# Startup input loads redistributed between the sync and scalar queues, with the first waits on them moved closer to their uses

A Trainium2 kernel in raw Bass, reviewed for correctness before it was run.

## The reference

~~~python
import numpy as np
import jax
import jax.numpy as jnp
def _softmax(x, axis=-1):
    return jax.nn.softmax(x, axis=axis)
def _gelu(x):
    return jax.nn.gelu(x, approximate=True)
def _silu(x):
    return jax.nn.silu(x)
def _sigmoid(x):
    return jax.nn.sigmoid(x)
def _layernorm(x, axis=-1, eps=1e-05):
    m = jnp.mean(x, axis=axis, keepdims=True)
    v = jnp.var(x, axis=axis, keepdims=True)
    return (x - m) / jnp.sqrt(v + eps)
def _scatter_add(tgt, idx, src, axis=0):
    return tgt.at[idx].add(src)
def _segment_sum(src, seg, n):
    return jax.ops.segment_sum(src, seg, n)
kernel_name = 'mk_vit_tower_d1_tok_img512_r4_1a7c7f'
def setup_inputs(seed: int=0):
    np.random.seed(seed)
    _w = jnp.asarray
    def _rec_inputs():
        import jax
        import jax.numpy as jnp
        _rk = jax.random.key(seed)
        x = -0.000392918 + 0.999932 * jax.random.normal(jax.random.fold_in(_rk, 1), (32, 1, 128, 128), jnp.float32)
        return x
    x = _rec_inputs()
    def _L0_tok_setup():
        import math
        import jax, jax.numpy as jnp
        import numpy as np
        PW = PH = 16
        EMB = 128
        HID = 128
        B, H, W = (64, 128, 128)
        L = H // PW * (W // PH)
        SIGMA_ZERO = 0.1
        def _f_noise(x):
            return jnp.sign(x) * jnp.sqrt(jnp.abs(x))
        def _noisy_linear(x, w, b, sw, sb, eps_in, eps_out):
            ei = _f_noise(eps_in)
            eo = _f_noise(eps_out)
            w_n = w + sw * (eo[:, None] * ei[None, :])
            b_n = b + sb * eo
            return x @ w_n.T + b_n
        def _unfold_patches(x):
            b = x.shape[0]
            p = x.reshape(b, H // PW, PW, W // PH, PH)
            p = p.transpose(0, 1, 3, 2, 4)
            return p.reshape(b, L, PW * PH)
        def _pos_encoding(x):
            pos = jnp.arange(L, dtype=jnp.float32)[:, None]
            div = jnp.exp(jnp.arange(0, EMB, 2, dtype=jnp.float32) * (-math.log(10000.0) / EMB))
            ang = pos * div
            pe = jnp.stack([jnp.sin(ang), jnp.cos(ang)], axis=-1).reshape(L, EMB)
            return x + pe[None, :, :]
        key = jax.random.key(seed)
        ks = jax.random.split(key, 12)
        in_f = PW * PH
        sig = SIGMA_ZERO / math.sqrt(in_f)
        bnd1 = 1.0 / math.sqrt(in_f)
        bnd3 = 1.0 / math.sqrt(HID)
        u = lambda k, shape, bnd: jax.random.uniform(k, shape, jnp.float32, -bnd, bnd)
        return {'inputs': jax.random.normal(ks[0], (B, 1, H, W), jnp.float32), 'W1_w': u(ks[1], (HID, in_f), bnd1), 'W1_b': u(ks[2], (HID,), bnd1), 'W1_sw': jnp.full((HID, in_f), sig, jnp.float32), 'W1_sb': jnp.full((HID,), sig, jnp.float32), 'W2_w': u(ks[3], (HID, in_f), bnd1), 'W2_b': u(ks[4], (HID,), bnd1), 'W2_sw': jnp.full((HID, in_f), sig, jnp.float32), 'W2_sb': jnp.full((HID,), sig, jnp.float32), 'W3_w': u(ks[5], (EMB, HID), bnd3), 'W3_b': u(ks[6], (EMB,), bnd3), 'eps_in1': jax.random.normal(ks[7], (in_f,), jnp.float32), 'eps_out1': jax.random.normal(ks[8], (HID,), jnp.float32), 'eps_in2': jax.random.normal(ks[9], (in_f,), jnp.float32), 'eps_out2': jax.random.normal(ks[10], (HID,), jnp.float32)}
    _L0_tok_all = _L0_tok_setup()
    _L0_tok_in = {k: v for k, v in _L0_tok_all.items() if k in ('W1_w', 'W1_b', 'W1_sw', 'W1_sb', 'W2_w', 'W2_b', 'W2_sw', 'W2_sb', 'W3_w', 'W3_b', 'eps_in1', 'eps_out1', 'eps_in2', 'eps_out2')}
    del _L0_tok_all
    def _L0_attn_setup():
        import jax, jax.numpy as jnp
        import numpy as np
        INNER_DIM = 64
        HEAD_NUM = 8
        D_MODEL = 128
        key = jax.random.key(seed)
        k1, k2, k3 = jax.random.split(key, 3)
        x = jax.random.normal(k1, (4, 512, D_MODEL), dtype=jnp.float32)
        kernel = jax.random.uniform(k2, (3 * HEAD_NUM, D_MODEL, INNER_DIM), dtype=jnp.float32, minval=-0.05, maxval=0.05)
        head_kernel = jax.random.uniform(k3, (INNER_DIM * HEAD_NUM, D_MODEL), dtype=jnp.float32, minval=-0.05, maxval=0.05)
        return {'x': x, 'kernel': kernel, 'head_kernel': head_kernel}
    _L0_attn_all = _L0_attn_setup()
    _L0_attn_in = {k: v for k, v in _L0_attn_all.items() if k in ('kernel', 'head_kernel')}
    del _L0_attn_all
    def _L0_ffn_setup():
        import jax, jax.numpy as jnp
        import numpy as np
        D = 128
        E = 8
        K = 2
        EXP = 4
        LN_EPS = 1e-05
        key = jax.random.key(seed)
        ks = jax.random.split(key, 8)
        B, T = (8, 512)
        Dh = D * EXP
        x = jax.random.normal(ks[0], (B, T, D), dtype=jnp.float32)
        ln_g = jnp.ones((D,), dtype=jnp.float32)
        ln_b = jnp.zeros((D,), dtype=jnp.float32)
        lim_r = np.sqrt(6.0 / (D + E)).astype(np.float32)
        w_r = jax.random.uniform(ks[1], (E, D), dtype=jnp.float32, minval=-lim_r, maxval=lim_r)
        b_r = jnp.zeros((E,), dtype=jnp.float32)
        lim1 = np.sqrt(6.0 / (D + Dh)).astype(np.float32)
        W1 = jax.random.uniform(ks[2], (E, D, Dh), dtype=jnp.float32, minval=-lim1, maxval=lim1)
        b1 = jnp.zeros((E, Dh), dtype=jnp.float32)
        W2 = jax.random.uniform(ks[3], (E, Dh, D), dtype=jnp.float32, minval=-lim1, maxval=lim1)
        b2 = jnp.zeros((E, D), dtype=jnp.float32)
        return {'x': x, 'ln_g': ln_g, 'ln_b': ln_b, 'w_r': w_r, 'b_r': b_r, 'W1': W1, 'b1': b1, 'W2': W2, 'b2': b2}
    _L0_ffn_all = _L0_ffn_setup()
    _L0_ffn_in = {k: v for k, v in _L0_ffn_all.items() if k in ('ln_g', 'ln_b', 'w_r', 'b_r', 'W1', 'b1', 'W2', 'b2')}
    del _L0_ffn_all
    return {'x': x, 'L0_tok_W1_w': _L0_tok_in['W1_w'], 'L0_tok_W1_b': _L0_tok_in['W1_b'], 'L0_tok_W1_sw': _L0_tok_in['W1_sw'], 'L0_tok_W1_sb': _L0_tok_in['W1_sb'], 'L0_tok_W2_w': _L0_tok_in['W2_w'], 'L0_tok_W2_b': _L0_tok_in['W2_b'], 'L0_tok_W2_sw': _L0_tok_in['W2_sw'], 'L0_tok_W2_sb': _L0_tok_in['W2_sb'], 'L0_tok_W3_w': _L0_tok_in['W3_w'], 'L0_tok_W3_b': _L0_tok_in['W3_b'], 'L0_tok_eps_in1': _L0_tok_in['eps_in1'], 'L0_tok_eps_out1': _L0_tok_in['eps_out1'], 'L0_tok_eps_in2': _L0_tok_in['eps_in2'], 'L0_tok_eps_out2': _L0_tok_in['eps_out2'], 'L0_attn_kernel': _L0_attn_in['kernel'], 'L0_attn_head_kernel': _L0_attn_in['head_kernel'], 'L0_ffn_ln_g': _L0_ffn_in['ln_g'], 'L0_ffn_ln_b': _L0_ffn_in['ln_b'], 'L0_ffn_w_r': _L0_ffn_in['w_r'], 'L0_ffn_b_r': _L0_ffn_in['b_r'], 'L0_ffn_W1': _L0_ffn_in['W1'], 'L0_ffn_b1': _L0_ffn_in['b1'], 'L0_ffn_W2': _L0_ffn_in['W2'], 'L0_ffn_b2': _L0_ffn_in['b2']}
def reference(x, L0_tok_W1_w, L0_tok_W1_b, L0_tok_W1_sw, L0_tok_W1_sb, L0_tok_W2_w, L0_tok_W2_b, L0_tok_W2_sw, L0_tok_W2_sb, L0_tok_W3_w, L0_tok_W3_b, L0_tok_eps_in1, L0_tok_eps_out1, L0_tok_eps_in2, L0_tok_eps_out2, L0_attn_kernel, L0_attn_head_kernel, L0_ffn_ln_g, L0_ffn_ln_b, L0_ffn_w_r, L0_ffn_b_r, L0_ffn_W1, L0_ffn_b1, L0_ffn_W2, L0_ffn_b2):
    import jax
    import jax.numpy as jnp
    def _L0_tok_ref(inputs, W1_w, W1_b, W1_sw, W1_sb, W2_w, W2_b, W2_sw, W2_sb, W3_w, W3_b, eps_in1, eps_out1, eps_in2, eps_out2):
        import math
        import jax, jax.numpy as jnp
        import numpy as np
        PW = PH = 16
        EMB = 128
        HID = 128
        B, H, W = (64, 128, 128)
        L = H // PW * (W // PH)
        SIGMA_ZERO = 0.1
        def _f_noise(x):
            return jnp.sign(x) * jnp.sqrt(jnp.abs(x))
        def _noisy_linear(x, w, b, sw, sb, eps_in, eps_out):
            ei = _f_noise(eps_in)
            eo = _f_noise(eps_out)
            w_n = w + sw * (eo[:, None] * ei[None, :])
            b_n = b + sb * eo
            return x @ w_n.T + b_n
        def _unfold_patches(x):
            b = x.shape[0]
            p = x.reshape(b, H // PW, PW, W // PH, PH)
            p = p.transpose(0, 1, 3, 2, 4)
            return p.reshape(b, L, PW * PH)
        def _pos_encoding(x):
            pos = jnp.arange(L, dtype=jnp.float32)[:, None]
            div = jnp.exp(jnp.arange(0, EMB, 2, dtype=jnp.float32) * (-math.log(10000.0) / EMB))
            ang = pos * div
            pe = jnp.stack([jnp.sin(ang), jnp.cos(ang)], axis=-1).reshape(L, EMB)
            return x + pe[None, :, :]
        x = _unfold_patches(inputs)
        g = _noisy_linear(x, W1_w, W1_b, W1_sw, W1_sb, eps_in1, eps_out1)
        x_gate = g * jnp.tanh(jax.nn.softplus(g))
        x_inner = _noisy_linear(x, W2_w, W2_b, W2_sw, W2_sb, eps_in2, eps_out2)
        x = x_gate * x_inner
        x = x @ W3_w.T + W3_b
        return _pos_encoding(x)
    def _L0_attn_ref(x, kernel, head_kernel):
        import jax, jax.numpy as jnp
        import numpy as np
        INNER_DIM = 64
        HEAD_NUM = 8
        D_MODEL = 128
        H, K = (HEAD_NUM, INNER_DIM)
        w = kernel.reshape(H, 3, kernel.shape[1], K)
        wq, wk, wv = (w[:, 0], w[:, 1], w[:, 2])
        q = jnp.einsum('bsd,hdk->bhsk', x, wq)
        k = jnp.einsum('bsd,hdk->bhsk', x, wk)
        v = jnp.einsum('bsd,hdk->bhsk', x, wv)
        scores = jnp.einsum('bhsk,bhtk->bhst', q, k) / jnp.sqrt(jnp.asarray(K, x.dtype))
        probs = jax.nn.softmax(scores, axis=-1)
        o = jnp.einsum('bhst,bhtk->bhsk', probs, v)
        B, _, S, _ = o.shape
        concated = jnp.transpose(o, (0, 2, 1, 3)).reshape(B, S, H * K)
        return jnp.einsum('bse,ed->bsd', concated, head_kernel)
    def _L0_ffn_ref(x, ln_g, ln_b, w_r, b_r, W1, b1, W2, b2):
        import jax, jax.numpy as jnp
        import numpy as np
        D = 128
        E = 8
        K = 2
        EXP = 4
        LN_EPS = 1e-05
        B, T, d = x.shape
        mu = jnp.mean(x, axis=-1, keepdims=True)
        var = jnp.mean(jnp.square(x - mu), axis=-1, keepdims=True)
        h = (x - mu) * jax.lax.rsqrt(var + LN_EPS) * ln_g + ln_b
        logits = jnp.einsum('btd,ed->bte', h, w_r) + b_r
        topk_vals, topk_idx = jax.lax.top_k(logits, K)
        gates = jax.nn.softmax(topk_vals, axis=-1)
        hf = h.reshape(B * T, d)
        hid = jax.nn.gelu(jnp.einsum('nd,edf->nef', hf, W1) + b1, approximate=False)
        expert_stack = jnp.einsum('nef,efd->ned', hid, W2) + b2
        idx_flat = topk_idx.reshape(B * T, K)
        gates_flat = gates.reshape(B * T, K)
        gathered = jnp.take_along_axis(expert_stack, idx_flat[:, :, None], axis=1)
        mixed = jnp.sum(gathered * gates_flat[:, :, None], axis=1).reshape(B, T, d)
        return x + mixed
    h = _L0_tok_ref(x, L0_tok_W1_w, L0_tok_W1_b, L0_tok_W1_sw, L0_tok_W1_sb, L0_tok_W2_w, L0_tok_W2_b, L0_tok_W2_sw, L0_tok_W2_sb, L0_tok_W3_w, L0_tok_W3_b, L0_tok_eps_in1, L0_tok_eps_out1, L0_tok_eps_in2, L0_tok_eps_out2)
    h = h + _L0_attn_ref(_layernorm(h, axis=-1), L0_attn_kernel, L0_attn_head_kernel)
    h = h + _L0_ffn_ref(_layernorm(h, axis=-1), L0_ffn_ln_g, L0_ffn_ln_b, L0_ffn_w_r, L0_ffn_b_r, L0_ffn_W1, L0_ffn_b1, L0_ffn_W2, L0_ffn_b2)
    return h
_drawn_inputs = setup_inputs
def setup_inputs(seed=0):
    import zlib
    import numpy as np
    out = dict(_drawn_inputs(seed))
    spreads = {'L0_tok_W1_sw': (0.0062500000931322575, 0.6),
     'L0_tok_W1_sb': (0.0062500000931322575, 0.6),
     'L0_tok_W2_sw': (0.0062500000931322575, 0.6),
     'L0_tok_W2_sb': (0.0062500000931322575, 0.6),
     'L0_ffn_ln_g': (1.0, 0.2),
     'L0_ffn_ln_b': (0.0, 0.1),
     'L0_ffn_b_r': (0.0, 0.303),
     'L0_ffn_b1': (0.0, 0.1),
     'L0_ffn_b2': (0.0, 0.1)}
    factors = {'L0_tok_W1_b': 3.312, 'L0_tok_W2_b': 3.449}
    for name, (base, spread) in spreads.items():
        noise = np.random.default_rng([zlib.crc32(name.encode()), seed]).standard_normal(out[name].shape)
        drawn = base * np.exp(spread * noise) if base else spread * noise
        out[name] = jnp.asarray(drawn.astype(out[name].dtype))
    for name, factor in factors.items():
        out[name] = (out[name] * factor).astype(out[name].dtype)
    return out
~~~

## The kernel before

This version passed the check below.

Parts that the change does not touch are left out, as marked.

~~~python
from contextlib import ExitStack
import concourse.bass as bass
from concourse import mybir
F32 = mybir.dt.float32
BF16 = mybir.dt.bfloat16
I32 = mybir.dt.int32
U32 = mybir.dt.uint32
ALU = mybir.AluOpType
ACT = mybir.ActivationFunctionType
AX_X = mybir.AxisListType.X
P = 128
IMAGES, SIDE, PATCH = 32, 128, 16
L = (SIDE // PATCH) ** 2
D = 128
PIX = PATCH * PATCH
NTOK = IMAGES * L
HEADS, HD = 8, 64
PAIRS = HEADS // 2
EXPERTS, HID = 8, 512
FC = HID // P
GROUP = 256
GROUPS = NTOK // GROUP
TILES = GROUP // P
IPG = GROUP // L
IPT = P // L
BANK = 512
EPS = 1e-5
ROWLEN = D + 1
EXPERT_TILE = 256
TAIL = 2 * GROUP + EXPERT_TILE
REGION = NTOK + TAIL
IDLE_ROWS = EXPERTS * REGION
TAIL_ROWS = EXPERTS * TAIL
C_IDENT = 0
C_UPPER = C_IDENT + P
C_POS = C_UPPER + P
C_IOTA = C_POS + D
C_EBASE = C_IOTA + TILES * EXPERTS
C_DEST = C_EBASE + TILES * EXPERTS
C_STEP = C_DEST + 2 * TILES
C_FULL = C_STEP + EXPERTS
C_BASE = C_FULL + EXPERTS
C_LOWER = C_BASE + EXPERTS
C_TAIL = C_LOWER + EXPERTS * EXPERTS
TAIL_R = TAIL // P
C_END = C_TAIL + EXPERTS * TAIL_R
T_W = 0
T_SW = T_W + 2 * 2 * P
T_EI = T_SW + 2 * 2 * P
T_VEC = T_EI + 4
T_W3 = T_VEC + 6
T_ROUTER = T_W3 + P
T_B1 = T_ROUTER + EXPERTS
T_END = T_B1 + EXPERTS * FC
R_EO = 0
R_B3 = R_EO + 2 * P
R_G = R_B3 + D
R_B = R_G + D
R_BR = R_B + D
R_B2 = R_BR + EXPERTS
R_END = R_B2 + EXPERTS * D
def constants():
# ... lines 63 to 71 left out
    table = np.stack([np.sin(angle), np.cos(angle)], axis=-1).reshape(L, D)
    c[:, C_POS:C_POS + D] = np.concatenate([table] * IPT)
    c[:, C_IOTA:C_EBASE] = np.tile(np.arange(EXPERTS), TILES)
    c[:, C_EBASE:C_DEST] = np.tile(np.arange(EXPERTS) * REGION, TILES)
    for k in range(2):
        for i in range(TILES):
            c[:, C_DEST + k * TILES + i] = p + i * P + k * NTOK
    c[:, C_STEP:C_FULL] = np.arange(EXPERTS) * EXPERT_TILE
    c[:, C_FULL:C_BASE] = np.arange(1, EXPERTS + 1) * EXPERT_TILE
    c[:, C_BASE:C_LOWER] = np.arange(EXPERTS) * REGION - IDLE_ROWS
    c[:, C_LOWER:C_TAIL] = (np.arange(EXPERTS)[None, :] <= np.arange(EXPERTS)[:, None]).reshape(-1)
    for e in range(EXPERTS):
        for r in range(TAIL_R):
            c[:, C_TAIL + TAIL_R * e + r] = 2 * NTOK + e * TAIL + TAIL_R * p + r
    return c
def vit_tower(nc, patches, small, rows, attn, E_W1, E_W2, consts, out):
    rows_dram = nc.dram_tensor("expert_rows", [IDLE_ROWS + EXPERTS * EXPERT_TILE, ROWLEN], F32, kind="Internal").ap()
    mixed_dram = nc.dram_tensor("chosen_rows", [2 * NTOK + TAIL_ROWS, D], F32, kind="Internal").ap()
    ctx = ExitStack()
    with ctx:
        def sb(name, shape, dt=F32):
            return ctx.enter_context(nc.sbuf_tensor(name, shape, dt))
        def sem(name):
            return ctx.enter_context(nc.semaphore(name))
        cst = sb("cst", [P, C_END])
        ident = cst[:, C_IDENT:C_IDENT + P]
        upper = sb("upper", [P, P], BF16)
        ones = sb("ones", [P, P], BF16)
        sm = sb("sm", [P, T_END])
        row = sb("row", [P, R_END])
        w_tokT = sm[:, T_W:T_SW].rearrange("p (n k h) -> p n k h", n=2, k=2)
        sw_tokT = sm[:, T_SW:T_EI].rearrange("p (n k h) -> p n k h", n=2, k=2)
        w3T = sm[:, T_W3:T_ROUTER]
        wrT = sm[:, T_ROUTER:T_B1]
        g_row, b_row, br_row = row[:, R_G:R_B], row[:, R_B:R_BR], row[:, R_BR:R_B2]
        b2_row = row[:, R_B2:R_END].rearrange("p (e d) -> p e d", e=EXPERTS)
        ei_abs = sb("ei_abs", [P, 4])
        ei_sgn = sb("ei_sgn", [P, 4])
# ... lines 110 to 118 left out
        bias_tok = sb("bias_tok", [P, 2])
        pos_b3 = sb("pos_b3", [P, D])
        at = sb("at", [P, 4, PAIRS, D])
        wqT, wkT, wo = at[:, 0], at[:, 1], at[:, 3]
# ... lines 123 to 126 left out
        tail = sb("tail", [P, EXPERTS, TAIL_R, ROWLEN])
        xT = sb("xT", [P, 2, NTOK])
        gpre = sb("gpre", [P, GROUP])
        gclip = sb("gclip", [P, GROUP])
# ... lines 131 to 177 left out
        topf = sb("topf", [P, TILES, 2])
        diff = sb("diff", [P, NTOK // P])
        ediff = sb("ediff", [P, NTOK // P])
        eone = sb("eone", [P, NTOK // P])
        onehot = sb("onehot", [P, 2, TILES, EXPERTS])
        picks = sb("picks", [P, TILES, EXPERTS], BF16)
# ... lines 184 to 187 left out
        slot = sb("slot", [P, 2 * TILES], U32)
        gates = sb("gates", [P, 2, NTOK // P])
        cnt = sb("cnt", [P, 2, EXPERTS])
        over = sb("over", [P, EXPERTS, EXPERTS])
# ... lines 192 to 204 left out
        ye = [sb(f"ye{h}", [P, D]) for h in range(2)]
        first = sb("first", [P, NTOK // P, D])
        second = sb("second", [P, NTOK // P, D])
        ps = ctx.enter_context(nc.psum_tensor("ps", [P, 8, BANK], F32))
        S_BANK, V_BANK, PT_BANK, O_BANK, Z_BANK, N_BANK = 0, 2, 3, 4, 5, 7
        VALUES_BANKS = (V_BANK, O_BANK)
        ROUTER_BANK, ROWS_BANK = PT_BANK, S_BANK + 1
        HID_BANKS = (0, 1, 5, 6)
        names = """cst_in vec_in small_in w3_in eo_in rows_in attn_in x_in0 x_in1 x_in2 ew_in noise_a noise_step w_noise
            bias_ready posb bf_ready run0 tail_ready qkT_p qkTs
            embed_p gpre_ready up_ready clip_ready exp_ready num_ready den_ready log_ready rec_ready fac_step
            gu_ready gnu_ready mT_ready w3_p ln1_step ln1_ln ln1_guess xn_ready xnT_p xnT_ready
# ... lines 217 to 222 left out
        def wait(eng, name, g, per=1, k=0):
            if isinstance(g, int) and g < 0:
                return
            eng.wait_ge(s[name], g * per + k + 1)
# ... lines 227 to 244 left out
        def apart(eng):
            eng.sem_inc(s["passed"])
        def g_is(g, n):
            return isinstance(g, int) and g == n
        def g_is_last(g):
            return g_is(g, GROUPS - 1)
        FIRST_STEP, LOOP_FROM, LOOP_TO, LAST_STEP = -3, 2, GROUPS - 3, GROUPS - 1
        def rows_at(g):
# ... lines 253 to 256 left out
        def has(g):
            return not isinstance(g, int) or 0 <= g < GROUPS
        def all_steps(eng, step):
            for g in range(FIRST_STEP, LOOP_FROM):
                step(g)
            with eng.Fori(LOOP_FROM, LOOP_TO) as g:
                step(g)
            for g in range(LOOP_TO, LAST_STEP + 1):
                step(g)
        def h_at(g):
            return h_all[:, g, :, :] if isinstance(g, int) else \
                h_all[:].rearrange("p g i d -> p (g i) d")[:, bass.ds(g * TILES, TILES), :]
        def h_tile(g, i):
            return h_all[:, g, i, :] if isinstance(g, int) else \
                h_all[:].rearrange("p g i d -> p (g i d)")[:, bass.ds(g * (TILES * D) + i * D, D)]
        MIX, MIX_DVE = 4, 3
        def h_and_norm(t):
            return h_all[:, t // TILES, t % TILES, :]
        def ring_at(j):
            return ring[:].rearrange("p j h c -> p (j h) c")[:, bass.ds((j % 2) * 2, 2), :]
        def z_src(q):
            return ps[:, Z_BANK + (q + 1) % 2, :].rearrange("p (h b t) -> p h b t", h=2, b=IPG)
        def z_dst(q):
            return zs[:, :, 2 * q:2 * q + 2, :].rearrange("p b h t -> p h b t")
        block = ctx.enter_context(nc.Block())
        @block.sync
        def _(sp):
            sp.dma_start(sm[:, T_EI:T_W3], small[:, T_EI:T_W3]).then_inc(s["vec_in"], 16)
            sp.dma_start(sm[:, T_W:T_EI], small[:, T_W:T_EI]).then_inc(s["small_in"], 16)
            sp.dma_start(row[:, R_EO:R_B3], rows[R_EO:R_B3].partition_broadcast(P)).then_inc(s["eo_in"], 16)
            sp.dma_start(sm[:, T_W3:T_END], small[:, T_W3:T_END]).then_inc(s["w3_in"], 16)
            sp.dma_start(at[:].rearrange("p a b c -> p (a b c)"), attn).then_inc(s["attn_in"], 16)
            sp.dma_start(row[:, R_B3:R_END], rows[R_B3:R_END].partition_broadcast(P)).then_inc(s["rows_in"], 16)
            sp.wait_ge(s["x_in2"], 16)
            sp.dma_start(ew1[:].rearrange("p e f -> p (e f)"), E_W1).then_inc(s["ew_in"], 16)
            sp.dma_start(ew2[:].rearrange("p e c d -> p (e c d)"), E_W2).then_inc(s["ew_in"], 16)
            sp.wait_ge(s["tail_ready"], 2)
            sp.dma_start(rows_dram[IDLE_ROWS:IDLE_ROWS + EXPERT_TILE, :].rearrange("(p r) c -> p r c", p=P),
                         tail[:, 0, 0:EXPERT_TILE // P, :]).then_inc(s["idle_out"], 16)
            sp.wait_ge(s["fill_step"], 2)
            for e in range(EXPERTS):
                n = sp.value_load(fill[0:1, e:e + 1], min_val=0, max_val=NTOK)
                dst = rows_dram[bass.ds(n + e * REGION, TAIL), :]
                sp.dma_start(dst.rearrange("(p r) c -> p r c", r=TAIL_R), tail[:, e, :, :])\
                    .then_inc(s["tail_out"], 16)
            def load_step(j, at_row, load_entries):
                sp.wait_ge(s["ring_free"], j + 1)
                apart(sp)
                sp.dma_start(ring_at(j), rows_dram[bass.ds(at_row, EXPERT_TILE), :].rearrange("(h p) c -> p h c", p=P))\
                    .then_inc(s["xe_in"], 16)
                load_entries()
                sp.wait_ge(s["xe_in"], (j + 1) * 16)
                apart(sp)
            def entries(n):
                if n % EXPERTS == 0:
                    sp.wait_ge(s["work_ready"], n // EXPERTS + 1)
                return entry(sp, n, 2, 0, IDLE_ROWS), entry(sp, n, 1, 1, EXPERTS), entry(sp, n, 0, 1, 6 * EXPERTS)
            total, (first_row, c, end) = 0, entries(0)
# ... lines 315 to 330 left out
            for h in range(2):
                sp.wait_ge(s[f"y_out{h}"], (total + 1) * 16)
            mv_ = mixed_dram[0:2 * NTOK, :].rearrange("(k t p) d -> k p t d", k=2, p=P)
            for q in range(NTOK // P // MIX):
                cols = slice(MIX * q, MIX * q + MIX)
                sp.dma_start(first[:, cols, :], mv_[0][:, cols, :]).then_inc(s[f"fin_in{q}"], 16)
                sp.dma_start(second[:, cols, :], mv_[1][:, cols, :]).then_inc(s[f"fin_in{q}"], 16)
            ov = out.rearrange("a l d -> (a l) d").rearrange("(t p) d -> p t d", p=P)
            for q in range(NTOK // P // MIX):
                cols = slice(MIX * q, MIX * q + MIX)
                sp.wait_ge(s["mix_step"], 2 * MIX_DVE * (q + 1))
                sp.wait_ge(s["mix_step_p"], 2 * (q + 1))
                sp.dma_start(ov[:, cols, :], first[:, cols, :]).then_inc(s["out_done"], 16)
            sp.wait_ge(s["out_done"], 16 * (NTOK // P // MIX))
        @block.gpsimd
        def _(pool):
            pool.memset(ones[:], 1.0).then_inc(s["bf_ready"], 1)
            pool.memset(run[:], 0.0).then_inc(s["run0"], 1)
            pool.memset(tail[:], 0.0).then_inc(s["tail_ready"], 1)
            pool.wait_ge(s["cst_in"], 16)
            pool.wait_ge(s["tail_ready"], 1)
            pool.tensor_copy(tail[:, :, :, D], cst[:, C_TAIL:C_END].rearrange("p (e r) -> p e r", e=EXPERTS))\
                .then_inc(s["tail_ready"], 1)
            pool.tensor_copy(dest[:].rearrange("p k i -> p (k i)"), cst[:, C_DEST:C_STEP])\
                .then_inc(s["send_step"], 1)
            pool.wait_ge(s["rows_in"], 16)
            pool.wait_ge(s["tail_ready"], 2)
            for h in range(2):
                pool.dma_start(mixed_dram[2 * NTOK + h * P:2 * NTOK + (h + 1) * P, :], tail[:, 0, 0, 0:D])\
                    .then_inc(s[f"y_out{h}"], 16)
            def probabilities(g, i):
                wait(pool, "e_ready", g, TILES, i)
                wait(pool, "soft_rec", g, TILES, i)
                wait(pool, "pt_p", g - 1, TILES, i)
                pool.tensor_tensor(prob[:, i, :, :], sx[:, i, :, :],
                                   srec[:, i, :].unsqueeze(2).broadcast_to([P, HEADS, L]), ALU.mult)\
                    .then_inc(s["prob_ready"], 1)
            def rows_to_send(g):
                wait(pool, "hh_ready", g, TILES, 1)
                pool.tensor_tensor(hg[:], hh[:], g_row.unsqueeze(1).broadcast_to([P, TILES, D]), ALU.mult)\
                    .then_inc(s["send_step"], 1)
                if not (isinstance(g, int) and g == 0):
                    pool.wait_ge(s["scattered"], g * (32 * TILES))
                wait(pool, "hft_p", g - 1)
                pool.wait_ge(s["send_step"], g * 4 + 1)
                apart(pool)
                for k in range(2):
                    pool.tensor_copy(send[k][:, :, D], dest[:, k, :]).then_inc(s["send_step"], 1)
                pool.wait_ge(s["send_step"], g * 4 + 2)
                pool.tensor_tensor(send[0][:, :, 0:D], hg[:], b_row.unsqueeze(1).broadcast_to([P, TILES, D]),
                                   ALU.add).then_inc(s["send_ready"], 1)
                pool.wait_ge(s["send_step"], g * 4 + 4)
                apart(pool)
                pool.tensor_scalar(dest[:], dest[:], float(GROUP), None, ALU.add).then_inc(s["send_step"], 1)
            def scatter(g):
                wait(pool, "slot_ready", g)
                wait(pool, "send_ready", g, 2, 1)
                pool.wait_ge(s["send_step"], g * 4 + 5)
                apart(pool)
                if isinstance(g, int) and g == GROUPS - 2:
                    pool.wait_ge(s["tail_out"], 16 * EXPERTS)
                for n in range(2 * TILES - 1):
                    scatter_tile(n)
            def scatter_tile(n):
# ... lines 395 to 426 left out
                    pool.indirect_dma_start(
                        mixed_dram, bass.IndirectOffsetOnAxis(ap=idx_now[h][:, 0:1], axis=0),
                        ye[h][:], None).then_inc(s[f"y_out{h}"], 16)
                load_end()
            def last_rows(n):
                if n == 0:
                    rows_to_send(GROUPS - 1)
                if n == 3:
                    wait(pool, "slot_ready", GROUPS - 1)
                    wait(pool, "send_ready", GROUPS - 1, 2, 1)
                if n in (3, 4):
                    for tile in range(TILES):
                        scatter_tile((n - 3) * TILES + tile)
            expert_steps(pool, results, last_rows)
            pool.wait_ge(s["hy_ready"], GROUPS * TILES)
            for q in range(NTOK // P // MIX):
                t = MIX * q + MIX_DVE
                pool.wait_ge(s["scaled"], 2 * q + 2)
                pool.tensor_tensor(first[:, t, :], first[:, t, :], h_and_norm(t), ALU.add)\
                    .then_inc(s["mix_step_p"], 1)
                pool.wait_ge(s["mix_step_p"], 2 * q + 1)
                pool.tensor_tensor(first[:, t, :], first[:, t, :], second[:, t, :], ALU.add)\
                    .then_inc(s["mix_step_p"], 1)
        @block.scalar
        def _(act):
            for n, (a, b) in enumerate(((0, GROUP), (GROUP, 4 * GROUP), (4 * GROUP, NTOK))):
                act.dma_start(xT[:, :, a:b], patches[:, :, a:b]).then_inc(s[f"x_in{n}"], 16)
                if n == 0:
                    act.dma_start(cst[:], consts).then_inc(s["cst_in"], 16)
            act.preload_act_table(ACT.Sqrt)
            act.wait_ge(s["vec_in"], 16)
            ei_in = sm[:, T_EI:T_VEC]
            ec_in = sm[:, T_VEC + 4:T_VEC + 6]
            act.activation(ei_abs[:], ei_in, ACT.Abs).then_inc(s["noise_a"], 1)
            act.activation(ei_sgn[:], ei_in, ACT.Sign).then_inc(s["noise_a"], 1)
            act.activation(ec_abs[:], ec_in, ACT.Abs).then_inc(s["noise_a"], 1)
            act.activation(ec_sgn[:], ec_in, ACT.Sign).then_inc(s["noise_a"], 1)
            act.wait_ge(s["noise_a"], 4)
            act.activation(ei_abs[:], ei_abs[:], ACT.Sqrt).then_inc(s["noise_a"], 1)
            act.activation(ec_abs[:], ec_abs[:], ACT.Sqrt).then_inc(s["noise_a"], 1)
            act.wait_ge(s["eo_in"], 16)
            eo_in = row[:, R_EO:R_B3].rearrange("p (n h) -> p n h", n=2)
            act.activation(eo_abs[:], eo_in, ACT.Abs).then_inc(s["noise_a"], 1)
            act.activation(eo_sgn[:], eo_in, ACT.Sign).then_inc(s["noise_a"], 1)
            act.wait_ge(s["noise_a"], 8)
            act.activation(eo_abs[:], eo_abs[:], ACT.Sqrt).then_inc(s["noise_a"], 1)
            act.preload_act_table_set("natural_log_exp_and_others")
            def qk_products_out():
                act.wait_ge(s["qkT_p"], 1)
                for par in range(2):
                    act.activation(qkT[:, par::2, :], ps[:, 2 + par, :].rearrange("p (a d) -> p a d", d=D), ACT.Copy,
                                   scale=HD ** -0.5).then_inc(s["qkTs"], 1)
            def linears_out(g):
                wait(act, "embed_p", g)
# ... lines 481 to 549 left out
            def step(g):
# ... lines 551 to 579 left out
                if has(g + 3):
                    gate_guess(g + 3)
                if g_is(g, FIRST_STEP + 1):
                    qk_products_out()
                if has(g - 1):
# ... lines 585 to 595 left out
            act.preload_act_table(ACT.Gelu)
            act.wait_ge(s["w3_in"], 16)
            def hidden(e, j, load_end):
                for f in range(FC):
# ... lines 600 to 614 left out
            act.wait_ge(s["gate_step"], 3)
            for q in range(NTOK // P // MIX):
                t = MIX * q + MIX_DVE
                act.wait_ge(s[f"fin_in{q}"], 32)
                for k, chosen in enumerate((first, second)):
                    act.activation(chosen[:, t, :], chosen[:, t, :], ACT.Copy, scale=gates[:, k, t:t + 1])\
                        .then_inc(s["scaled"], 1)
        @block.vector
        def _(dve):
            dve.wait_ge(s["noise_a"], 6)
            dve.tensor_tensor(ei[:], ei_abs[:], ei_sgn[:], ALU.mult).then_inc(s["noise_step"], 1)
            dve.tensor_tensor(ec[:], ec_abs[:], ec_sgn[:], ALU.mult).then_inc(s["noise_step"], 1)
            dve.wait_ge(s["noise_step"], 2)
            dve.tensor_tensor(bias_t[:], sm[:, T_VEC + 2:T_VEC + 4], ec[:], ALU.mult).then_inc(s["noise_step"], 1)
            dve.wait_ge(s["noise_step"], 3)
            dve.tensor_tensor(bias_tok[:], bias_t[:], sm[:, T_VEC:T_VEC + 2], ALU.add).then_inc(s["bias_ready"], 1)
            dve.wait_ge(s["noise_a"], 9)
            dve.tensor_tensor(eo[:], eo_abs[:], eo_sgn[:], ALU.mult).then_inc(s["noise_step"], 1)
            dve.wait_ge(s["noise_step"], 4)
            dve.wait_ge(s["small_in"], 16)
            for n in range(2):
                for k in range(2):
                    dve.scalar_tensor_tensor(noise[:, n, k, :], eo[:, n, :], ei[:, 2 * n + k:2 * n + k + 1],
                                             sw_tokT[:, n, k, :], ALU.mult, ALU.mult).then_inc(s["noise_step"], 1)
            dve.wait_ge(s["noise_step"], 8)
            dve.tensor_tensor(w_tokT, w_tokT, noise[:], ALU.add).then_inc(s["w_noise"], 1)
            dve.wait_ge(s["cst_in"], 16)
            dve.tensor_copy(upper[:], cst[:, C_UPPER:C_UPPER + P]).then_inc(s["bf_ready"], 1)
            dve.wait_ge(s["rows_in"], 16)
            dve.tensor_tensor(pos_b3[:], cst[:, C_POS:C_POS + D], row[:, R_B3:R_G], ALU.add).then_inc(s["posb"], 1)
            dve.wait_ge(s["run0"], 1)
            def newton(name, g, per, k, ve, r, n, to):
                dve.scalar_tensor_tensor(n, r, -0.5, r, ALU.mult, ALU.mult).then_inc(s[name], 1)
                wait(dve, name, g, per, k)
                dve.tensor_tensor(n, n, ve, ALU.mult).then_inc(s[name], 1)
                wait(dve, name, g, per, k + 1)
                dve.scalar_tensor_tensor(to, n, 1.5, r, ALU.add, ALU.mult).then_inc(s[name], 1)
                wait(dve, name, g, per, k + 2)
            def gate_clip(g):
                wait(dve, "gpre_ready", g)
                dve.tensor_scalar(gclip[:], gpre[:], 20.0, None, ALU.min).then_inc(s["clip_ready"], 1)
            def gate_fraction(g):
                wait(dve, "exp_ready", g)
                dve.scalar_tensor_tensor(gnum[:], gexp[:], 2.0, gexp[:], ALU.add, ALU.mult).then_inc(s["num_ready"], 1)
                wait(dve, "num_ready", g)
                dve.tensor_scalar(gden[:], gnum[:], 2.0, None, ALU.add).then_inc(s["den_ready"], 1)
            def gated(g):
                wait(dve, "rec_ready", g)
                dve.scalar_tensor_tensor(gleft[:], gden[:], -1.0, grec[:], ALU.mult, ALU.mult)\
                    .then_inc(s["fac_step"], 1)
                wait(dve, "fac_step", g, 2, 0)
                dve.scalar_tensor_tensor(gfac[:], gleft[:], 2.0, grec[:], ALU.add, ALU.mult)\
                    .then_inc(s["fac_step"], 1)
                wait(dve, "fac_step", g, 2, 1)
                wait(dve, "gnu_ready", g)
                wait(dve, "w3_p", g - 1)
                dve.tensor_tensor(mT[:], gfac[:], gnu[:], ALU.mult).then_inc(s["mT_ready"], 1)
            def token_norm(g):
                wait(dve, "w3_p", g)
                if isinstance(g, int) and g == 0:
                    dve.wait_ge(s["posb"], 1)
                h0 = h_at(g)
                dve.tensor_tensor(h0, ps[:, N_BANK, 0:GROUP].rearrange("p (i d) -> p i d", i=TILES),
                                  pos_b3[:].unsqueeze(1).broadcast_to([P, TILES, D]), ALU.add)\
                    .then_inc(s["ln1_step"], 1)
                wait(dve, "ln1_step", g, LN1, 0)
                for i in range(TILES):
                    dve.bn_stats(st1[:, i, :], h_tile(g, i)).then_inc(s["ln1_step"], 1)
                for i in range(TILES):
                    wait(dve, "ln1_step", g, LN1, 1 + i)
                    apart(dve)
                    dve.bn_aggr(mv1[:, i, :], st1[:, i, :]).then_inc(s["ln1_step"], 1)
                wait(dve, "ln1_step", g, LN1, 4)
                dve.tensor_scalar(ve1[:], mv1[:, :, 1], EPS, None, ALU.add).then_inc(s["ln1_step"], 1)
            def token_norm_out(g):
                wait(dve, "ln1_guess", g)
                newton("ln1_step", g, LN1, 6, ve1[:], r1[:], n1[:], rstd1[:])
                wait(dve, "xnT_p", g - 1)
                for i in range(TILES):
                    ins = dve.tensor_scalar(xn[:, i, :], h_tile(g, i), mv1[:, i, 0:1], rstd1[:, i:i + 1],
                                            ALU.subtract, ALU.mult)
                    ins.then_inc(s["xn_ready"], 1)
            def soft_a(g, i):
                wait(dve, "s_p", g, TILES, i)
                sc = ps[:, S_BANK + i, :].rearrange("p (h t) -> p h t", h=HEADS)
                dve.tensor_reduce(smax[:, i, :], sc, AX_X, ALU.max).then_inc(s["soft_max"], 1)
# ... lines 701 to 734 left out
            def route_a(g):
# ... lines 736 to 751 left out
                done(6)
                iota = cst[:, C_IOTA:C_EBASE].rearrange("p (i e) -> p i e", i=TILES)
                for k in range(2):
                    dve.tensor_tensor(onehot[:, k], iota, topf[:, :, k].unsqueeze(2).broadcast_to([P, TILES, EXPERTS]),
# ... lines 756 to 764 left out
            def route_b(g):
# ... lines 766 to 768 left out
                dve.tensor_tensor(slot8[:], router_at(g, 32, TILES * EXPERTS).rearrange("p (i e) -> p i e", i=TILES),
                                  cst[:, C_EBASE:C_DEST].rearrange("p (i e) -> p i e", i=TILES), ALU.add)\
                    .then_inc(s["route_step"], 1)
                done(13)
# ... lines 773 to 776 left out
                done(15)
                if not (isinstance(g, int) and g == 0):
                    dve.wait_ge(s["scattered"], g * (32 * TILES))
                dve.tensor_copy(slot[:], slotf[:].rearrange("p k i -> p (k i)")).then_inc(s["slot_ready"], 1)
            def diff_at(g):
                return diff[:, g * TILES:(g + 1) * TILES] if isinstance(g, int) else \
                    diff[:, bass.ds(g * TILES, TILES)]
            def step(g):
# ... lines 785 to 810 left out
                if has(g - 1):
                    route_b(g - 1)
                if isinstance(g, int) and g == GROUPS - 2:
                    dve.wait_ge(s["fill_p"], 1)
                    dve.tensor_copy(cnt[:, 0], router_at(g - 1, 64, EXPERTS)).then_inc(s["fill_step"], 1)
                    dve.wait_ge(s["fill_step"], 1)
                    dve.tensor_copy(fill[:], cnt[:, 0]).then_inc(s["fill_step"], 1)
            lower = cst[:, C_LOWER:C_TAIL].rearrange("p (a b) -> p a b", a=EXPERTS)
            def by_expert(v):
                return v.unsqueeze(1).broadcast_to([P, EXPERTS, EXPERTS])
            def full_steps():
# ... lines 822 to 824 left out
                dve.tensor_tensor(over[:], cnt[:, 0].unsqueeze(2).broadcast_to([P, EXPERTS, EXPERTS]),
                                  by_expert(cst[:, C_FULL:C_BASE]), ALU.is_ge).then_inc(s["full_step"], 1)
                done(2)
                dve.tensor_reduce(steps[:, 0], over[:], AX_X, ALU.add).then_inc(s["full_step"], 1)
# ... lines 829 to 831 left out
                dve.tensor_scalar(work_f[:, 0, 1, :], steps[:, 0], 1.0, None, ALU.max).then_inc(s["full_step"], 1)
                dve.scalar_tensor_tensor(rel[:], steps[:, 0], 1.0, cst[:, C_BASE:C_LOWER], ALU.min, ALU.mult)\
                    .then_inc(s["full_step"], 1)
                done(4)
# ... lines 836 to 841 left out
            def rest_steps():
# ... lines 843 to 847 left out
                dve.tensor_tensor(over[:], cnt[:, 1].unsqueeze(2).broadcast_to([P, EXPERTS, EXPERTS]),
                                  by_expert(cst[:, C_STEP:C_FULL]), ALU.is_gt).then_inc(s["rest_step"], 1)
                done(2)
                dve.tensor_reduce(rel[:], over[:], AX_X, ALU.add).then_inc(s["rest_step"], 1)
# ... lines 852 to 857 left out
                dve.scalar_tensor_tensor(work_f[:, 1, 2, :], steps[:, 0], float(EXPERT_TILE),
                                         cst[:, C_EBASE:C_EBASE + EXPERTS], ALU.mult, ALU.add)\
                    .then_inc(s["rest_step"], 1)
                done(5)
# ... lines 862 to 923 left out
            dve.wait_ge(s["gate_step"], 3)
            for q in range(NTOK // P // MIX):
                tiles = range(MIX * q, MIX * q + MIX_DVE)
                dve.wait_ge(s[f"fin_in{q}"], 32)
                for t in tiles:
                    dve.scalar_tensor_tensor(first[:, t, :], first[:, t, :], gates[:, 0, t:t + 1], h_and_norm(t),
                                             ALU.mult, ALU.add).then_inc(s["mix_step"], 1)
                for n, t in enumerate(tiles):
                    dve.wait_ge(s["mix_step"], 2 * MIX_DVE * q + n + 1)
                    dve.scalar_tensor_tensor(first[:, t, :], second[:, t, :], gates[:, 1, t:t + 1],
                                             first[:, t, :], ALU.mult, ALU.add).then_inc(s["mix_step"], 1)
        @block.tensor
        def _(pe):
            def qk_products():
                pe.wait_ge(s["attn_in"], 16)
                for h in range(HEADS):
                    a, par = h // 2, h % 2
                    r = slice(par * HD, par * HD + HD)
                    last = pe.matmul(ps[:, 2 + par, a * D:(a + 1) * D], wkT[r, a, :], wqT[r, a, :],
                                     start=True, stop=True)
                last.then_inc(s["qkT_p"], 1)
            def embed(g):
                if isinstance(g, int) and g <= 1:
                    pe.wait_ge(s[f"x_in{g}"], 16)
                    pe.wait_ge(s["w_noise"], 1)
                if isinstance(g, int) and g == 4:
                    pe.wait_ge(s["x_in2"], 16)
                if isinstance(g, int) and g <= 2:
                    wait(pe, "up_ready", g - 1)
                else:
                    wait(pe, "z_out", g - 3, 4, 3)
                for n in range(2):
                    for k in range(2):
                        last = pe.matmul(ps[:, Z_BANK, n * GROUP:(n + 1) * GROUP], w_tokT[:, n, k, :], xT_at(g, k),
                                         start=(k == 0), stop=(k == 1))
                last.then_inc(s["embed_p"], 1)
            def xT_at(g, k):
                return xT[:, k, g * GROUP:(g + 1) * GROUP] if isinstance(g, int) else \
                    xT[:].rearrange("p k t -> p (k t)")[:, bass.ds(g * GROUP + k * NTOK, GROUP)]
            def project(g):
                wait(pe, "mT_ready", g)
                wait(pe, "xnT_ready", g - 1)
                for i in range(TILES):
                    last = pe.matmul(ps[:, N_BANK, i * D:(i + 1) * D], mT[:, i * P:(i + 1) * P], w3T,
                                     start=True, stop=True)
                last.then_inc(s["w3_p"], 1)
            def turn_norm(g):
                for i in range(TILES):
                    wait(pe, "xn_ready", g, TILES, i)
                    last = pe.transpose(ps[:, N_BANK, GROUP + i * P:GROUP + (i + 1) * P], xn[:, i, :], ident)
                last.then_inc(s["xnT_p"], 1)
            def z(g, q):
                wait(pe, "xnT_ready", g)
                if isinstance(g, int) and g == 0:
                    pe.wait_ge(s["qkTs"], 2)
                if q == 0:
                    wait(pe, "z_out", g - 1, 4, 2)
                elif q == 1 and has(g + 2):
                    wait(pe, "up_ready", g + 2)
                elif q == 1:
                    wait(pe, "z_out", g - 1, 4, 3)
                else:
                    wait(pe, "z_out", g, 4, q - 2)
                for k in range(2):
                    last = pe.matmul(ps[:, Z_BANK + (q + 1) % 2, k * GROUP:(k + 1) * GROUP], qkT[:, 2 * q + k, :],
                                     xnT[:], start=True, stop=True)
# ... lines 990 to 1059 left out
            def ranks(g):
                wait(pe, "route_step", g, ROUTE, 12)
                if isinstance(g, int) and g == 0:
                    pe.wait_ge(s["bf_ready"], 2)
                o = router_at(g, 32, TILES * EXPERTS)
# ... lines 1065 to 1071 left out
            def step(g):
# ... lines 1073 to 1079 left out
                if has(g + 2):
                    project(g + 2)
                if g_is(g, FIRST_STEP + 1):
                    qk_products()
                if has(g):
# ... lines 1085 to 1087 left out
                    z(g + 1, 1)
                if has(g):
                    attend(g, 0)
                if has(g + 1):
                    z(g + 1, 2)
                if has(g):
                    turn_probs(g, 1)
                if has(g + 1):
                    z(g + 1, 3)
                if has(g - 1):
                    turn_rows(g - 1)
                if has(g):
                    attend(g, 1)
                if has(g - 1):
                    logits(g - 1)
                if has(g + 2):
                    turn_norm(g + 2)
                if g_is_last(g):
                    return
                if has(g):
                    out_project(g)
                if has(g - 1):
                    ranks(g - 1)
                if isinstance(g, int) and g == GROUPS - 2:
                    count(g - 1, "fill_p")
            pe.wait_ge(s["cst_in"], 16)
            pe.wait_ge(s["w3_in"], 16)
            all_steps(pe, step)
            first_ends = end_of(pe, 0), end_of(pe, 1)
            out_project(GROUPS - 1)
            ranks(GROUPS - 2)
            pe.wait_ge(s["ew_in"], 32)
            wait(pe, "h1_ready", GROUPS - 1)
            def turn(j):
                pe.wait_ge(s["xe_ready"], j + 1)
                pe.transpose(ps[:, 2, 0:P], xe[0][:, 0:D], ident)
                pe.wait_ge(s["ring_free"], j + 3)
                pe.transpose(ps[:, 2, P:2 * P], xe[1][:, 0:D], ident).then_inc(s["xet_p"], 1)
            turn(0)
            wait(pe, "route_step", GROUPS - 2, ROUTE, 13)
            def expert(e, j, load_end):
                load_end()
                pe.wait_ge(s["xeT_ready"], j + 1)
                for f in range(FC):
                    pe.matmul(ps[:, HID_BANKS[f], 0:EXPERT_TILE],
                              ew1[:, e, f * P:(f + 1) * P], xeT[:], start=True, stop=True)\
                        .then_inc(s["hid_p"], 1)
                turn(j + 1)
                for f in range(FC):
                    pe.wait_ge(s["hid_ready"], j * FC + f + 1)
                    if f == 0:
                        pe.wait_ge(s["ye_ready"], j * 2 + 2)
# ... lines 1140 to 1154 left out
def _laid_out(i):
# ... lines 1156 to 1160 left out
    tok, ffn = "L0_tok_", "L0_ffn_"
    patches = t("x").reshape(IMAGES, SIDE // PATCH, PATCH, SIDE // PATCH, PATCH).transpose(2, 4, 0, 1, 3)
    patches = patches.reshape(2, P, NTOK).transpose(1, 0, 2)
    def linear(w):
        return t(tok + w).T.reshape(2, P, P).transpose(1, 0, 2).reshape(P, 2 * P)
    small = np.concatenate(
# ... lines 1167 to 1169 left out
        + [t(tok + "W3_w").T, t(ffn + "w_r").T, cols(t(ffn + "b1").reshape(-1), EXPERTS * FC)], axis=1)
    rows = np.concatenate([t(tok + "eps_out1"), t(tok + "eps_out2"), t(tok + "W3_b"), t(ffn + "ln_g"),
                           t(ffn + "ln_b"), t(ffn + "b_r"), t(ffn + "b2").reshape(-1)])
    k = t("L0_attn_kernel").reshape(PAIRS, 2, 3, D, HD)
# ... lines 1174 to 1178 left out
    w2 = t(ffn + "W2").reshape(EXPERTS, FC, P, D).transpose(2, 0, 1, 3).reshape(P, EXPERTS * FC * D)
    return {"patches": patches, "small": small, "rows": rows, "attn": attn, "w1": w1, "w2": w2,
            "constants": constants()}
def kernel(**inputs):
# ... lines 1183 to 1188 left out
    for name, a in _laid_out(inputs).items():
        a = _np.ascontiguousarray(a)
        arrays[f"in_{name}_dram"] = a
        args.append(nc.dram_tensor(f"in_{name}_dram", a.shape, _mybir.dt.from_np(a.dtype), kind="ExternalInput").ap())
    args.append(nc.dram_tensor("out_0_dram", (IMAGES, L, D), F32, kind="ExternalOutput").ap())
# ... lines 1194 to 1197 left out
~~~

## The change

The change shortens the start of the kernel by reordering the input DMAs, so that the data the first groups need arrives first. The patch and constant loads move from the scalar queue to the sync queue, and the scalar queue issues only the small `eo_in` row load that its own noise chain needs. The waits on `rows_in`, and PE's waits on `cst_in` and `w3_in`, move from the engine prologues to the first use of the data or shortly before it: into `token_norm(0)`, `rows_to_send(0)` and `project(0)`.

~~~diff
--- before.py
+++ after.py
@@ -280,13 +280,19 @@
             return zs[:, :, 2 * q:2 * q + 2, :].rearrange("p b h t -> p h b t")
         block = ctx.enter_context(nc.Block())
         @block.sync
         def _(sp):
+            def load_patches(n, a, b):
+                sp.dma_start(xT[:, :, a:b], patches[:, :, a:b]).then_inc(s[f"x_in{n}"], 16)
             sp.dma_start(sm[:, T_EI:T_W3], small[:, T_EI:T_W3]).then_inc(s["vec_in"], 16)
             sp.dma_start(sm[:, T_W:T_EI], small[:, T_W:T_EI]).then_inc(s["small_in"], 16)
-            sp.dma_start(row[:, R_EO:R_B3], rows[R_EO:R_B3].partition_broadcast(P)).then_inc(s["eo_in"], 16)
+            load_patches(0, 0, GROUP)
+            sp.dma_start(cst[:], consts).then_inc(s["cst_in"], 16)
+            load_patches(1, GROUP, 4 * GROUP)
             sp.dma_start(sm[:, T_W3:T_END], small[:, T_W3:T_END]).then_inc(s["w3_in"], 16)
             sp.dma_start(at[:].rearrange("p a b c -> p (a b c)"), attn).then_inc(s["attn_in"], 16)
+            sp.dma_start(row[:, R_B3:R_END], rows[R_B3:R_END].partition_broadcast(P)).then_inc(s["rows_in"], 16)
+            load_patches(2, 4 * GROUP, NTOK)
             sp.dma_start(row[:, R_B3:R_END], rows[R_B3:R_END].partition_broadcast(P)).then_inc(s["rows_in"], 16)
             sp.wait_ge(s["x_in2"], 16)
             sp.dma_start(ew1[:].rearrange("p e f -> p (e f)"), E_W1).then_inc(s["ew_in"], 16)
             sp.dma_start(ew2[:].rearrange("p e c d -> p (e c d)"), E_W2).then_inc(s["ew_in"], 16)
@@ -352,9 +358,8 @@
             pool.tensor_copy(tail[:, :, :, D], cst[:, C_TAIL:C_END].rearrange("p (e r) -> p e r", e=EXPERTS))\
                 .then_inc(s["tail_ready"], 1)
             pool.tensor_copy(dest[:].rearrange("p k i -> p (k i)"), cst[:, C_DEST:C_STEP])\
                 .then_inc(s["send_step"], 1)
-            pool.wait_ge(s["rows_in"], 16)
             pool.wait_ge(s["tail_ready"], 2)
             for h in range(2):
                 pool.dma_start(mixed_dram[2 * NTOK + h * P:2 * NTOK + (h + 1) * P, :], tail[:, 0, 0, 0:D])\
                     .then_inc(s[f"y_out{h}"], 16)
@@ -365,8 +370,10 @@
                 pool.tensor_tensor(prob[:, i, :, :], sx[:, i, :, :],
                                    srec[:, i, :].unsqueeze(2).broadcast_to([P, HEADS, L]), ALU.mult)\
                     .then_inc(s["prob_ready"], 1)
             def rows_to_send(g):
+                if g_is(g, 0):
+                    pool.wait_ge(s["rows_in"], 16)
                 wait(pool, "hh_ready", g, TILES, 1)
                 pool.tensor_tensor(hg[:], hh[:], g_row.unsqueeze(1).broadcast_to([P, TILES, D]), ALU.mult)\
                     .then_inc(s["send_step"], 1)
                 if not (isinstance(g, int) and g == 0):
@@ -448,12 +455,9 @@
                 pool.tensor_tensor(first[:, t, :], first[:, t, :], second[:, t, :], ALU.add)\
                     .then_inc(s["mix_step_p"], 1)
         @block.scalar
         def _(act):
-            for n, (a, b) in enumerate(((0, GROUP), (GROUP, 4 * GROUP), (4 * GROUP, NTOK))):
-                act.dma_start(xT[:, :, a:b], patches[:, :, a:b]).then_inc(s[f"x_in{n}"], 16)
-                if n == 0:
-                    act.dma_start(cst[:], consts).then_inc(s["cst_in"], 16)
+            act.dma_start(row[:, R_EO:R_B3], rows[R_EO:R_B3].partition_broadcast(P)).then_inc(s["eo_in"], 16)
             act.preload_act_table(ACT.Sqrt)
             act.wait_ge(s["vec_in"], 16)
             ei_in = sm[:, T_EI:T_VEC]
             ec_in = sm[:, T_VEC + 4:T_VEC + 6]
@@ -639,10 +643,8 @@
             dve.wait_ge(s["noise_step"], 8)
             dve.tensor_tensor(w_tokT, w_tokT, noise[:], ALU.add).then_inc(s["w_noise"], 1)
             dve.wait_ge(s["cst_in"], 16)
             dve.tensor_copy(upper[:], cst[:, C_UPPER:C_UPPER + P]).then_inc(s["bf_ready"], 1)
-            dve.wait_ge(s["rows_in"], 16)
-            dve.tensor_tensor(pos_b3[:], cst[:, C_POS:C_POS + D], row[:, R_B3:R_G], ALU.add).then_inc(s["posb"], 1)
             dve.wait_ge(s["run0"], 1)
             def newton(name, g, per, k, ve, r, n, to):
                 dve.scalar_tensor_tensor(n, r, -0.5, r, ALU.mult, ALU.mult).then_inc(s[name], 1)
                 wait(dve, name, g, per, k)
@@ -669,11 +671,14 @@
                 wait(dve, "gnu_ready", g)
                 wait(dve, "w3_p", g - 1)
                 dve.tensor_tensor(mT[:], gfac[:], gnu[:], ALU.mult).then_inc(s["mT_ready"], 1)
             def token_norm(g):
+                if g_is(g, 0):
+                    dve.wait_ge(s["rows_in"], 16)
+                    dve.tensor_tensor(pos_b3[:], cst[:, C_POS:C_POS + D], row[:, R_B3:R_G], ALU.add)\
+                        .then_inc(s["posb"], 1)
+                    dve.wait_ge(s["posb"], 1)
                 wait(dve, "w3_p", g)
-                if isinstance(g, int) and g == 0:
-                    dve.wait_ge(s["posb"], 1)
                 h0 = h_at(g)
                 dve.tensor_tensor(h0, ps[:, N_BANK, 0:GROUP].rearrange("p (i d) -> p i d", i=TILES),
                                   pos_b3[:].unsqueeze(1).broadcast_to([P, TILES, D]), ALU.add)\
                     .then_inc(s["ln1_step"], 1)
@@ -960,8 +965,11 @@
             def xT_at(g, k):
                 return xT[:, k, g * GROUP:(g + 1) * GROUP] if isinstance(g, int) else \
                     xT[:].rearrange("p k t -> p (k t)")[:, bass.ds(g * GROUP + k * NTOK, GROUP)]
             def project(g):
+                if g_is(g, 0):
+                    pe.wait_ge(s["cst_in"], 16)
+                    pe.wait_ge(s["w3_in"], 16)
                 wait(pe, "mT_ready", g)
                 wait(pe, "xnT_ready", g - 1)
                 for i in range(TILES):
                     last = pe.matmul(ps[:, N_BANK, i * D:(i + 1) * D], mT[:, i * P:(i + 1) * P], w3T,
@@ -1109,10 +1117,8 @@
                 if has(g - 1):
                     ranks(g - 1)
                 if isinstance(g, int) and g == GROUPS - 2:
                     count(g - 1, "fill_p")
-            pe.wait_ge(s["cst_in"], 16)
-            pe.wait_ge(s["w3_in"], 16)
             all_steps(pe, step)
             first_ends = end_of(pe, 0), end_of(pe, 1)
             out_project(GROUPS - 1)
             ranks(GROUPS - 2)
~~~

## The check

The check is the build for the chip, then a run in the instruction-level simulator with its race detector on. The run must end, and the outputs must be finite and agree with the reference within bounds. The ways it can end:

A. it passes
B. a data race: two accesses to the same memory (SBUF, PSUM or DRAM) that nothing orders, a PSUM bank conflict among them
C. a semaphore race: a wait that different increments can meet, or an increment or clear that is not ordered with a wait and can change what the wait sees
D. deadlock or hang: instructions wait on each other for ever, whether the build finds the cycle, the simulator stops, or the run times out
E. NaN or inf turns up in an output or on the way
F. wrong values: finite, but they differ from the reference by more than the check allows
G. a read of memory that was never written or still holds another tile's data, or an access out of bounds
H. the build refuses the kernel: no space, an operand or instruction that the hardware rules do not allow, or a check of the builder such as low-precision accumulation
I. the chip stops the program with an error

## The review, before the run

**Row table (least trusted place).** After the change the sync block issues this load twice:

`sp.dma_start(row[:, R_B3:R_END], rows[R_B3:R_END].partition_broadcast(P)).then_inc(s["rows_in"], 16)`

One copy is the added line before `load_patches(2, 4 * GROUP, NTOK)`. The other is the old line, kept as context just after it. No wait stands between them: the first `sp.wait_ge` is on `x_in2`, after both.

- **Bytes written.** Both DMAs write the same 3·128 + 8 + 1024 = 1416 floats on each of 128 partitions, about 725 KB. Nothing orders write against write. The Trainium skill's DMA page says that sharing a queue or engine does not order two DMAs, and that only a completed semaphore wait does.
- **Counts.** `rows_in` now reaches 32, while both visible readers wait for 16: `dve.wait_ge(s["rows_in"], 16)` in `token_norm(0)` and `pool.wait_ge(s["rows_in"], 16)` in `rows_to_send(0)`. With both DMAs in flight, 16 can be a mixture of their per-engine increments.
- **Reads.** Suppose the first DMA always finishes first. DVE then reads `row[:, R_B3:R_G]` into `pos_b3`, and GpSimd later reads `g_row` and `b_row`. The second DMA sits behind a 1 MiB patch load and may still be writing. No wait for 32 exists on either reader, so a write and a read remain unordered.
- **Values.** Both copies carry the same data, so the numbers would be right. The fault is one of ordering only.

A race detector therefore has a write/write pair, a write/read pair and an ambiguous wait. The data pair exists whether or not the queue is treated as FIFO. The ambiguous wait needs unordered completions. The second DMA's write also precedes its increment, so the memory race should be reported first.

Elsewhere, DMAs in flight together on one semaphore are waited on for their total (`ew_in` at 32, `fin_in` at 32, `tail_out` at `16 * EXPERTS`). `rows_in` breaks that pattern.

**Other moves, checked:**

- `x_in0..2`: three patch loads to disjoint column ranges, one semaphore each. `embed` waits on `x_in0`, `x_in1` and, at g = 4, `x_in2`. The ranges 0–256, 256–1024 and 1024–2048 match. Safe.
- `eo_in`: now issued on the scalar queue, once. ACT still waits for 16 before reading `row[:, R_EO:R_B3]`, which is disjoint from the duplicated range. Safe.
- `cst_in`: issued once. DVE and GpSimd keep their prologue waits. PE's wait moves to `project(0)`, which runs in step -2 before `turn_norm(0)`, the first visible use of `ident`. `embed` and `qk_products` need no `cst`. Safe.
- `w3_in`: PE's wait stands before the first matmul that uses `w3T`, and the router weights come later in PE order. ACT keeps its own wait for `b1`. Safe.
- `posb`: `token_norm(0)` writes `pos_b3`, increments `posb`, waits for 1, then reads it. `cst` was already waited for on DVE. Safe apart from the row race.
- The `g_is(g, 0)` guards need a Python 0. The loop starts at 2, and the old code already tested for integer 0 in `token_norm` and `rows_to_send`. The guarded code is emitted once.
- GpSimd's early wait on `rows_in` did not protect the `mixed_dram` tail writes, which read `tail` and still wait for `tail_ready` at 2. Safe.
- Deadlock: every moved wait is on a DMA that SP issues before its first wait. All are satisfied.
- PSUM banks, shapes and arithmetic are unchanged. The extra DMA has the legal shape of its twin, so the build should accept it.

Chances: A 4, B 69, C 23, D 1, E 0, F 1, G 1, H 1, I 0.

Forecast: B.

## The result

The version failed with a data race.

~~~text
RaceCondition: Single-core race (core 0)
WRITE(row) without proper synchronization with prior op WRITE(row) that updates rows_in to 16, but this WRITE only waited on rows_in >= 0. Both are SDMA packets (numbered per (queue, engine) ring, over the whole run, in the order their producers registered them): prior is packets on HWDGE queue of SP (qSPDynamicHW) engines 0,1,2,3,4,5,6,7,8,9,10,11,12,13,14,15 (#7 on engine 0); current is packets on HWDGE queue of SP (qSPDynamicHW) engines 0,1,2,3,4,5,6,7,8,9,10,11,12,13,14,15 (#9 on engine 0): same ring (engine 0), but no packet from #7 up to (not including) #9 carries DMB or WB, and a bit on [cut]
Prior Instruction I-59 :  SP DMACopy out=[dt.float32@row_set+256:[[1672, 128], [1, 1416]]] in=[dt.float32@in_rows_dram_set+256:[[0, 128], [1, 1416]]] queue=qSPDynamicHW mode=Copy oob_is_err=True cce_op=AluOpType.bypass single_packet=False ant_dge_precooked=True  update:S[rows_in]+=16
Current Instruction I-61 :  SP DMACopy out=[dt.float32@row_set+256:[[1672, 128], [1, 1416]]] in=[dt.float32@in_rows_dram_set+256:[[0, 128], [1, 1416]]] queue=qSPDynamicHW mode=Copy oob_is_err=True cce_op=AluOpType.bypass single_packet=False ant_dge_precooked=True  update:S[rows_in]+=16
~~~

## The repair

A later version passed the same check. Against the failing version:

~~~diff
--- before.py
+++ after.py
@@ -286,19 +286,18 @@
             sp.dma_start(sm[:, T_EI:T_W3], small[:, T_EI:T_W3]).then_inc(s["vec_in"], 16)
             sp.dma_start(sm[:, T_W:T_EI], small[:, T_W:T_EI]).then_inc(s["small_in"], 16)
             load_patches(0, 0, GROUP)
             sp.dma_start(cst[:], consts).then_inc(s["cst_in"], 16)
             load_patches(1, GROUP, 4 * GROUP)
             sp.dma_start(sm[:, T_W3:T_END], small[:, T_W3:T_END]).then_inc(s["w3_in"], 16)
             sp.dma_start(at[:].rearrange("p a b c -> p (a b c)"), attn).then_inc(s["attn_in"], 16)
             sp.dma_start(row[:, R_B3:R_END], rows[R_B3:R_END].partition_broadcast(P)).then_inc(s["rows_in"], 16)
             load_patches(2, 4 * GROUP, NTOK)
-            sp.dma_start(row[:, R_B3:R_END], rows[R_B3:R_END].partition_broadcast(P)).then_inc(s["rows_in"], 16)
             sp.wait_ge(s["x_in2"], 16)
             sp.dma_start(ew1[:].rearrange("p e f -> p (e f)"), E_W1).then_inc(s["ew_in"], 16)
             sp.dma_start(ew2[:].rearrange("p e c d -> p (e c d)"), E_W2).then_inc(s["ew_in"], 16)
             sp.wait_ge(s["tail_ready"], 2)
             sp.dma_start(rows_dram[IDLE_ROWS:IDLE_ROWS + EXPERT_TILE, :].rearrange("(p r) c -> p r c", p=P),
                          tail[:, 0, 0:EXPERT_TILE // P, :]).then_inc(s["idle_out"], 16)
             sp.wait_ge(s["fill_step"], 2)
             for e in range(EXPERTS):
                 n = sp.value_load(fill[0:1, e:e + 1], min_val=0, max_val=NTOK)
~~~

## Why

The sync block starts the same load twice. The change added this line before `load_patches(2, 4 * GROUP, NTOK)` and left the original standing right after it:

`sp.dma_start(row[:, R_B3:R_END], rows[R_B3:R_END].partition_broadcast(P)).then_inc(s["rows_in"], 16)`

The message fits these two lines. `R_B3` is 2·128 = 256 and `R_END` is 1672, so each load writes 1416 floats per partition from offset 256. That is the access `row_set+256:[[1672, 128], [1, 1416]]` printed for both I-59 and I-61.

Counting the sync block's DMAs from zero, the added row load is number 7, `load_patches(2, ...)` is 8, and the kept row load is 9. This agrees with `#7 on engine 0` and `#9 on engine 0`.

I-61 is issued with no wait in front of it. The first wait in the block, `sp.wait_ge(s["x_in2"], 16)`, comes after it, so the checker reports that it `only waited on rows_in >= 0`. A wait in front of it until `rows_in` reached 16 would have ordered it behind I-59. The shared ring is not accepted as an order, because `no packet from #7 up to (not including) #9 carries DMB or WB`. The Trainium skill's DMA page says the same: descriptors on one ring start in order, but an earlier write need not have finished when a later one does.

A second defect follows from the same duplicate. `rows_in` now reaches 32, while DVE in `token_norm(0)` and GpSimd in `rows_to_send(0)` wait for 16. Both loads add to the count, so 16 can be a mixture of increments from the two. Even if the first load supplied all 16, the second could still be writing `row` while they read it. The printed message is cut and names only the pair of writes, so it does not show whether these would have been reported too.

The repair is one deletion: the second load, after `load_patches(2, ...)`. With one writer there is no write pair, and `rows_in` ends at 16, so both waits mean that all of `row[:, R_B3:R_END]` has landed. This is a cure, not a silencing: the unordered access is gone, and no wait or annotation was adjusted to hide it.

Every other part of the change stays in the repaired version, which passes. As far as this check goes, that clears the patch and constant loads moved to the sync queue, the `eo_in` load on the scalar queue, and the waits moved into `token_norm`, `rows_to_send` and `project`.

Deleting the earlier copy instead would also leave a single writer (not run). Raising the two waits to 32 would protect the reads behind them but leave the two writes unordered (not run).

## On a chip

The overlapping writes alone would do no harm, since both carry the same bytes from the same source. The wait for 16 could do harm: by the Trainium skill's DMA page, two DMAs in flight on one semaphore can fill its count before the first has fully landed, so `pos_b3` or the rows sent to the experts could be built from stale bytes. No chip run is shown, and here an engine would have to run ahead by its share of a 1 MiB patch load and of the second row load.

## The review in hindsight

The forecast and the cause were right. What decided it was reading the unchanged context line next to the added one, then checking that "No wait stands between them". The choice of a memory race over a semaphore race also matched the report.

One statement is too strong: "Both copies carry the same data, so the numbers would be right. The fault is one of ordering only." That holds for the two overlapping writes. It does not hold for a reader released at 16 by increments from both loads, because part of `row` may then not have been written by either. The review had itself noted, under Counts, that 16 "can be a mixture of their per-engine increments", which already contradicts it.

## What to carry to other kernels

When a change moves a DMA, search the new text for the old line as well: a diff that adds a load and keeps its twin as context has copied it, not moved it. Add up the increments on each load's semaphore and compare the total with every wait. When a total of 32 stands against waits for 16 and nothing holds the second DMA back until the first has completed, look for a second writer and for a wait that a mixture of completions can meet. Identical data or a shared queue does not order two DMA writes; a wait for the first one's full completion count before the second is issued does.
